# A change to a kernel

A Trainium2 kernel in Tile for eight cores. Each change is traced through the code before it is run; then its result is given, and at the end why.

## The inputs

From the reference program:

~~~python
kernel_name = 'mk_sandwich_d1_jaxref_r8_27681c'
~~~

The reference program's inputs, by name, type and shape, before any split over the cores:

~~~text
L0_attn_x: bfloat16 [16, 256, 256]
L0_attn_wq_codes: bfloat16 [256, 2048]
L0_attn_wq_scales: bfloat16 [8, 2048]
L0_attn_bq: bfloat16 [2048]
L0_attn_wk_codes: bfloat16 [256, 2048]
L0_attn_wk_scales: bfloat16 [8, 2048]
L0_attn_bk: bfloat16 [2048]
L0_attn_wv_codes: bfloat16 [256, 2048]
L0_attn_wv_scales: bfloat16 [8, 2048]
L0_attn_bv: bfloat16 [2048]
L0_attn_wo_codes: bfloat16 [2048, 256]
L0_attn_wo_scales: bfloat16 [64, 256]
L0_attn_bo: bfloat16 [256]
L0_ffn_gate_weight: bfloat16 [64, 256]
L0_ffn_Wg: bfloat16 [64, 176, 256]
L0_ffn_Wu: bfloat16 [64, 176, 256]
L0_ffn_Wd: bfloat16 [64, 256, 176]
L0_ffn_Sg: bfloat16 [352, 256]
L0_ffn_Su: bfloat16 [352, 256]
L0_ffn_Sd: bfloat16 [256, 352]
~~~

## The kernel

This version passes the check below.

~~~python
import math
import concourse.bass as bass
from concourse import mybir
from concourse.libnrt import PhysicalAddress
from concourse.masks import make_identity
from concourse.replica_groups import get_dma_mask_from_physical, logical_to_physical_core_id
FP = mybir.dt.float32
BF = mybir.dt.bfloat16
U32 = mybir.dt.uint32
I32 = mybir.dt.int32
I16 = mybir.dt.int16
ALU = mybir.AluOpType
ACT = mybir.ActivationFunctionType
AX = mybir.AxisListType
PSUM = bass.MemoryType.PSUM
DRAM = bass.MemoryType.DRAM
RG = [list(range(8))]
NH = 16
def route_to_rank0(tc, cc, sem, dst, src):
    for arm in tc.SwitchCoreId([mybir.EngineType.Pool]):
        rank = arm.logical % 8
        base = arm.logical - rank
        phys = [logical_to_physical_core_id(base + r, arm.node_id_4) for r in range(8)]
        masks = [get_dma_mask_from_physical(phys[r], phys[0]) for r in range(1, 8)]
        if rank:
            to = PhysicalAddress.from_phys(phys[0])
            cc.remote_dma(dst[:, rank - 1], src, remote_sem=sem, pid=to.pnc, routing_id=to.rid, dma_engine_mask=masks[rank - 1])
        else:
            cc.wait_inc(sem, sum(bin(m).count("1") for m in masks), acquire=[dst])
EPS = 1e-5
def input_shard_spec():
    a = ("core_a", "core_b", "hbm")
    return {
        "L0_ffn_Wg": (a, None, None),
        "L0_ffn_Wu": (a, None, None),
        "L0_ffn_Wd": (a, None, None),
    }
def kernel(tc, ins, outs):
    nc = tc.nc
    out = outs[0]
    pid = nc.partition_id()
    V, S, G, T = nc.vector, nc.scalar, nc.gpsimd, nc.tensor
    dma = nc.sync.dma_start
    x = ins["L0_attn_x"]
    SCALE = 1.0 / math.sqrt(128.0)
    with (
        tc.sbuf_pool(name="per", bufs=1) as per,
        tc.tile_pool(name="wk", bufs=2) as wk,
        tc.tile_pool(name="dr", bufs=1, space=DRAM) as dr,
    ):
        pa_cm = tc.tile_pool(name="pa", bufs=1)
        pa = pa_cm.__enter__()
        ps_cm = tc.tile_pool(name="ps", bufs=2, space=PSUM)
        ps = ps_cm.__enter__()
        def psg(shape, dt=FP, name="g"):
            return ps.tile(shape, dt, tag="g", bufs=3, name=name)
        def pss(shape, dt=FP, name="s"):
            return ps.tile(shape, dt, tag="s", bufs=2, name=name)
        xt = per.tile([128, 4, 256], BF, name="xt")
        for i2 in range(2):
            dma(
                out=xt[:, 2 * i2 : 2 * i2 + 2, :],
                in_=x[bass.ds(pid + 8 * i2, 1)].rearrange("b (t p) d -> p (b t) d", p=128),
            )
        wqkv = {n: pa.tile([128, 2, 2048], BF, name=f"w{n}") for n in "qkv"}
        scq = {n: [] for n in "qkv"}
        braw = per.tile([48, 128], BF, name="braw")
        for hg in range(4):
            cs = slice(hg * 512, hg * 512 + 512)
            for n in "qkv":
                sc = pa.tile([128, 512], BF, tag="sc", bufs=12, name="sc")
                q = nc.scalar.dma_start if hg == 0 and n != "v" else dma
                q(out=wqkv[n][:, :, cs], in_=ins[f"L0_attn_w{n}_codes"].rearrange("(p k) f -> p k f", k=2)[:, :, cs])
                sv = ins[f"L0_attn_w{n}_scales"][:, cs]
                (nc.scalar.dma_start if hg == 0 and n == "q" else dma)(out=sc[:], in_=sv.unsqueeze(1).to_broadcast([8, 16, 512]))
                scq[n].append(sc)
            if hg == 0:
                for i, n in enumerate("qkv"):
                    dma(out=braw[16 * i : 16 * i + 16], in_=ins[f"L0_attn_b{n}"].rearrange("(h d) -> h d", d=128))
        wo = per.tile([128, 16, 256], BF, name="wo")
        dma(out=wo[:], in_=ins["L0_attn_wo_codes"].rearrange("(k p) f -> p k f", p=128))
        sv = ins["L0_attn_wo_scales"].rearrange("(k b) f -> b k f", b=4)
        wosc = pa.tile([128, 16, 256], BF, name="wosc")
        for b in range(4):
            dma(out=wosc[32 * b : 32 * b + 32], in_=sv[b : b + 1].to_broadcast([32, 16, 256]))
        bo = per.tile([1, 256], BF, name="bo")
        dma(out=bo[:], in_=ins["L0_attn_bo"].rearrange("(o f) -> o f", o=1))
        gwr = per.tile([64, 256], BF, name="gwr")
        dma(out=gwr[:], in_=ins["L0_ffn_gate_weight"][:, :])
        wgT = per.tile([128, 2, 1408], BF, name="wgT")
        wuT = per.tile([128, 2, 1408], BF, name="wuT")
        wdT = per.tile([128, 2, 2048], BF, name="wdT")
        sgT = per.tile([128, 2, 352], BF, name="sgT")
        suT = per.tile([128, 2, 352], BF, name="suT")
        sdT = per.tile([128, 3, 256], BF, name="sdT")
        MD = (0, 48)
        MS = (0, 128, 224)
        dmat = nc.sync.dma_start_transpose
        for dst, n in ((sgT, "Sg"), (suT, "Su")):
            dmat(out=dst[:], in_=ins[f"L0_ffn_{n}"][:, :])
        for dst, n in ((wgT, "Wg"), (wuT, "Wu")):
            dmat(out=dst[:], in_=ins[f"L0_ffn_{n}"].rearrange("e m h -> (e m) h"))
        for i, c in enumerate(MD):
            dmat(out=wdT[:, i : i + 1, :], in_=ins["L0_ffn_Wd"].rearrange("e h m -> (e h) m")[:, c : c + 128])
        for i, c in enumerate(MS):
            dmat(out=sdT[:, i : i + 1, :], in_=ins["L0_ffn_Sd"][:, c : c + 128])
        def rstd_of(mv, n, name):
            r = wk.tile([128, n], FP, tag="rstd", name=name)
            V.tensor_scalar(r[:], mv[:, :, 1], EPS, None, ALU.add)
            G.tensor_tensor(r[:], r[:], mhalf[:, 0:n], ALU.pow)
            return r
        def normed(dst, src, mv, r):
            nm = wk.tile([128, 1], FP, tag="nm", name="nm")
            V.scalar_tensor_tensor(nm[:], mv[:, 1, 0:1], -1.0, r[:, 1:2], ALU.mult, ALU.mult)
            S.activation(dst[:, 1, :], src[:, 1, :], ACT.Identity, bias=nm[:], scale=r[:, 1:2])
            V.tensor_scalar(dst[:, 0, :], src[:, 0, :], mv[:, 0, 0:1], r[:, 0:1], ALU.subtract, ALU.mult)
        def stats(mv, i, src):
            st = wk.tile([128, 6], FP, tag="bst", bufs=4, name="bst")
            V.bn_stats(st[:], src)
            V.bn_aggr(mv[:, i, :], st[:])
        def deq(n, hg, eng):
            w = wqkv[n][:, :, hg * 512 : hg * 512 + 512]
            eng.tensor_tensor(w, w, scq[n][hg][:].unsqueeze(1).to_broadcast([128, 2, 512]), ALU.mult)
        ms = tc.manual_schedule()
        ms.__enter__()
        warm = per.tile([128, 512], BF, name="warm")
        V.memset(warm[:], 0.0)
        wp = pss([128, 512], name="wp")
        for _ in range(14):
            T.matmul(wp[:], warm[:, 0:128], warm[:], start=True, stop=True)
        mhalf = per.tile([128, 4], FP, name="mhalf")
        G.memset(mhalf[:], -0.5)
        ident = per.tile([128, 128], BF, name="ident")
        make_identity(nc, ident[:])
        xn = per.tile([128, 4, 256], BF, name="xn")
        xT = per.tile([128, 2, 512], BF, name="xT")
        mvx = []
        for b in range(2):
            mv0 = wk.tile([128, 2, 2], FP, tag="mv", name="mv0")
            for tt in range(2):
                stats(mv0, tt, xt[:, 2 * b + tt, :])
            mvx.append((mv0, rstd_of(mv0, 2, "r0")))
        for b in range(2):
            mv0, r0 = mvx[b]
            pt = psg([128, 2, 256], BF, name="xTp")
            for tt in range(2):
                t = 2 * b + tt
                V.tensor_scalar(xn[:, t, :], xt[:, t, :], mv0[:, tt, 0:1], r0[:, tt : tt + 1], ALU.subtract, ALU.mult)
                for k in range(2):
                    T.transpose(pt[:, k, tt * 128 : tt * 128 + 128], xn[:, t, :].rearrange("p (c k) -> p k c", k=2)[:, k, :], ident[:])
            S.copy(xT[:, :, b * 256 : b * 256 + 256], pt[:])
            if b == 0:
                deq("q", 0, V)
                deq("k", 0, V)
                bqk = per.tile([128, 48], FP, name="bqk")
                bt = psg([128, 48], BF, name="bTp")
                T.transpose(bt[:], braw[:], ident[0:48, 0:48])
                V.tensor_copy(bqk[:], bt[:])
                deq("v", 0, V)
        bvT = per.tile([128, 16], BF, name="bvT")
        V.tensor_copy(bvT[:], bqk[:, 32:48])
        for hg in range(1, 4):
            deq("v", hg, G)
        identf = ones = tri = onesE = pcol_i = pcol = colE = colJ = row_i = row = selE = sel = HM = colH = selX = hi_pos = row0 = ioH = ioL = jq = gtab = gown = cf = coef = allx = yd = zz = A2 = selB = allr = dmask = None
        def const_side():
            nonlocal identf, ones, tri, onesE, pcol_i, pcol, colE, colJ, row_i, row, selE, sel, HM, colH, selX, hi_pos, row0, ioH, ioL, jq, gtab, gown, cf, coef, allx, yd, zz, A2, selB, allr, dmask
            identf = per.tile([128, 128], FP, name="identf")
            make_identity(nc, identf[:])
            ones = per.tile([128, 128], BF, name="ones")
            G.memset(ones[:], 1.0)
            yield
            tri = per.tile([128, 128], BF, name="tri")
            G.affine_select(out=tri[:], in_=ones[:], pattern=[[1, 128]], compare_op=ALU.is_ge, fill=0.0, base=0, channel_multiplier=-1)
            onesE = per.tile([128, 63], BF, name="onesE")
            G.memset(onesE[:], 0.0)
            yield
            G.memset(onesE[:, 31:32], 1.0)
            pcol_i = per.tile([128, 1], I32, name="pcol_i")
            G.iota(pcol_i[:], pattern=[[0, 1]], base=0, channel_multiplier=1)
            pcol = per.tile([128, 1], FP, name="pcol")
            yield
            G.tensor_copy(pcol[:], pcol_i[:])
            dmask = per.tile([128, 1], FP, name="dmask")
            G.tensor_scalar(dmask[:], pcol[:], 79.5, None, ALU.is_gt)
            def fiota(name, shape, pattern, base=0, dt=FP, rr=None, **kw):
                t = per.tile(shape, dt, name=name)
                G.iota(t[:] if rr is None else t[:].rearrange(rr, **kw), pattern=pattern, base=base, channel_multiplier=0, allow_small_or_imprecise_dtypes=True)
                return t
            colE = fiota("colE", [128, 128], [[0, 16], [1, 8]], rr="p (q e) -> p q e", e=8)
            colJ = fiota("colJ", [128, 128], [[1, 16], [0, 8]], rr="p (q e) -> p q e", e=8)
            row_i = per.tile([128, 2], I32, name="row_i")
            yield
            V.tensor_scalar(row_i[:, 0:1], pcol_i[:], 7, None, ALU.bitwise_and)
            V.tensor_scalar(row_i[:, 1:2], pcol_i[:], 3, None, ALU.logical_shift_right)
            row = per.tile([128, 2], FP, name="row")
            G.tensor_copy(row[:], row_i[:])
            yield
            selE = per.tile([128, 128], BF, name="selE")
            V.tensor_scalar(selE[:], colE[:], row[:, 0:1], None, ALU.is_equal)
            sel = per.tile([128, 128], BF, name="sel")
            V.scalar_tensor_tensor(sel[:], colJ[:], row[:, 1:2], selE[:], ALU.is_gt, ALU.mult)
            yield
            HM = per.tile([96, 12, 8], BF, name="HM")
            colH = fiota("colH", [96, 96], [[1, 12], [0, 8]], rr="p (q e) -> p q e", e=8)
            V.tensor_scalar(HM[:].rearrange("p a b -> p (a b)"), colH[:], row[0:96, 1:2], None, ALU.is_equal)
            yield
            selX = per.tile([96, 8, 8], BF, name="selX")
            V.tensor_copy(selX[:], selE[0:96, 0:8].unsqueeze(1).to_broadcast([96, 8, 8]))
            hi_pos = per.tile([96, 1], FP, name="hi_pos")
            V.tensor_scalar(hi_pos[:], row[0:96, 1:2], 0.5, None, ALU.is_gt)
            yield
            V.tensor_scalar(selX[:, 0, :], selX[:, 0, :], hi_pos[:], None, ALU.mult)
            row0 = per.tile([96, 1], FP, name="row0")
            V.tensor_scalar(row0[:], pcol[0:96], 0.5, None, ALU.is_lt)
            ioH = fiota("ioH", [128, 96], [[1, 12], [0, 8]], dt=I16, rr="p (q e) -> p q e", e=8)
            yield
            ioL = fiota("ioL", [128, 64], [[1, 8], [0, 8]], dt=I16, rr="p (q e) -> p q e", e=8)
            jq = [fiota(f"jq{hb}", [128, 16, 64], [[128, 16], [0, 64]], base=128 + 2048 * hb, dt=BF) for hb in range(2)]
            gtab = fiota("gtab", [32, 8, 4], [[2, 8], [16, 2], [1, 2]], rr="p r (a b) -> p r a b", b=2)
            gown = per.tile([32, 4], FP, name="gown")
            V.tensor_copy(gown[:].rearrange("p (o f) -> p o f", o=1), gtab[:, bass.ds(pid, 1), :])
            yield
            cf = per.tile([32, 4], BF, name="cf")
            V.tensor_scalar(cf[:], gown[:], pcol[0:32], None, ALU.is_gt)
            coef = per.tile([32, 4, 128], BF, name="coef")
            G.tensor_copy(coef[:], cf[:].unsqueeze(2).to_broadcast([32, 4, 128]))
            yield
            allx = dr.tile([4224, 320], BF, name="allx")
            yd = dr.tile([4224, 256], BF, name="yd")
            zz = per.tile([128, 320], BF, name="zz")
            G.memset(zz[:], 0.0)
            yield
            dma(out=allx[0:128, :], in_=zz[:])
            dma(out=yd[:].rearrange("(a p) f -> p a f", p=128), in_=zz[:, 0:256].unsqueeze(1).to_broadcast([128, 33, 256]))
            selB = per.tile([8, 8, 96], BF, name="selB")
            G.tensor_copy(selB[:], ident[0:8, 0:8].unsqueeze(2).to_broadcast([8, 8, 96]))
            allr = [per.tile([128, 7, 2, 256], BF, name=f"allr{i2}") for i2 in range(2)]
            for a in allr:
                G.memset(a[:], 0.0)
            A2 = per.tile([8, 96], FP, name="A2")
            G.memset(A2[:], 0.0)
            yield
        oT = per.tile([128, NH, 512], BF, name="oT")
        qk_t = {}
        v_t = {}
        on_t = {}
        vvs = [pa.tile([128, 2, 4, 132], BF, name=f"vv{i}") for i in range(3)]
        for vv in vvs:
            V.memset(vv[:, :, :, 128:129], 1.0)
        def qk_head(b, hg, j):
            if j == 0:
                qk_t[b, hg] = pa.tile([128, 2, 4, 256], BF, tag="qk", bufs=3, name="qk")
            h = hg * 4 + j
            p = psg([128, 2, 256])
            for i, n in enumerate("qk"):
                for k in range(2):
                    T.matmul(p[:, i, :], wqkv[n][:, k, h * 128 : h * 128 + 128], xT[:, k, b * 256 : b * 256 + 256], start=(k == 0), stop=(k == 1))
            for i in range(2):
                if i == 1 and j % 2 == 1:
                    V.tensor_scalar(qk_t[b, hg][:, i, j, :], p[:, i, :], bqk[:, 16 * i + h : 16 * i + h + 1], None, ALU.add)
                else:
                    S.activation(qk_t[b, hg][:, i, j, :], p[:, i, :], ACT.Identity, bias=bqk[:, 16 * i + h : 16 * i + h + 1])
        def v_tile(b, hg, tt):
            if tt == 0:
                v_t[b, hg] = vvs[(b * 4 + hg) % 3]
            t = 2 * b + tt
            p = psg([128, 512])
            for k in range(2):
                T.matmul(p[:], xT[:, k, t * 128 : t * 128 + 128], wqkv["v"][:, k, hg * 512 : hg * 512 + 512], start=(k == 0), stop=(k == 1))
            V.tensor_copy(v_t[b, hg][:, tt, :, 0:128], p[:].rearrange("p (h d) -> p h d", d=128))
        def qkv(b, hg):
            return [lambda j=j: qk_head(b, hg, j) for j in range(4)] + [lambda tt=tt: v_tile(b, hg, tt) for tt in range(2)]
        def scores(b, hg, jp):
            pT = pa.tile([128, 2, 2, 256], BF, tag="pT", bufs=3, name="pT")
            qk = qk_t[b, hg]
            for jj in range(2):
                sp = pss([128, 2, 256], name="sp")
                for kt in range(2):
                    T.matmul(sp[:, kt, :], qk[:, 1, jp * 2 + jj, kt * 128 : kt * 128 + 128], qk[:, 0, jp * 2 + jj, :], start=True, stop=True)
                S.activation(pT[:, jj], sp[:], ACT.Exp, scale=SCALE)
            return pT
        def av(b, hg, jp, pT, qt):
            vt = v_t[b, hg]
            if jp == 0 and qt == 0:
                on_t[b, hg] = wk.tile([128, 2, 4, 128], BF, tag="on", bufs=2, name="on")
            on = on_t[b, hg]
            op = ps.tile([128, 2, 129], FP, tag="o", bufs=2, name="op")
            for jj in range(2):
                for kt in range(2):
                    T.matmul(op[:, jj, :], pT[:, jj, kt, qt * 128 : qt * 128 + 128], vt[:, kt, jp * 2 + jj, 0:129], start=(kt == 0), stop=(kt == 1))
            rec = recs[b][:, (hg * 2 + jp) * 2 + qt]
            V.reciprocal(rec, op[:, :, 128:129])
            V.tensor_tensor(on[:, qt, jp * 2 : jp * 2 + 2, :], op[:, :, 0:128], rec.to_broadcast([128, 2, 128]), ALU.mult)
        recs = [per.tile([128, 16, 2, 1], FP, name=f"recs{b}") for b in range(2)]
        def row_sums_safe(b):
            rv = recs[b][:].rearrange("p u j o -> p (u j o)")
            lo = wk.tile([128, 32], FP, tag="glo", bufs=1, name="glo")
            V.tensor_scalar(lo[:], rv, 1e25, None, ALU.is_lt)
            okb = wk.tile([128, 32], BF, tag="gok", bufs=1, name="gok")
            V.scalar_tensor_tensor(okb[:], rv, 1e-30, lo[:], ALU.is_gt, ALU.mult)
            yield
            op = psg([1, 32], name="okp")
            T.matmul(op[:], ones[:, 0:1], okb[:], start=True, stop=True)
            okn = wk.tile([1, 1], FP, tag="gokn", bufs=1, name="gokn")
            V.tensor_reduce(okn[:], op[:], AX.X, ALU.add)
            V.tensor_copy(oki[b][:], okn[:])
            yield
        oki = [per.tile([1, 1], I32, name=f"oki{b}") for b in range(2)]
        qkf = pa.tile([128, 2, 256], BF, name="qkf")
        vf = pa.tile([128, 2, 132], BF, name="vf")
        nm = pa.tile([128, 2], FP, name="nmf")
        pf = pa.tile([128, 256], FP, name="pf")
        pfT = pa.tile([128, 2, 128], BF, name="pfT")
        recq = pa.tile([128, 1], FP, name="recf")
        onf = pa.tile([128, 128], FP, name="onf")
        def redo(b):
            ok = nc.values_load(oki[b][0:1, 0:1], engines=GE, min_val=0, max_val=4096)
            with tc.If(ok != 4096):
                bank = ap_t[b][:].rearrange("p a f -> p (a f)")
                cb = b * 256
                with tc.For_i(0, NH, iteration_sync="reg_based") as h:
                    V.memset(vf[:, :, 128:129], 1.0)
                    for i, n in enumerate("qk"):
                        for k in range(2):
                            T.matmul(bank[:, i * 256 : i * 256 + 256], wqkv[n][:, k, bass.ds(h * 128, 128)], xT[:, k, cb : cb + 256], start=(k == 0), stop=(k == 1))
                    for i in range(2):
                        V.tensor_scalar(qkf[:, i, :], bank[:, i * 256 : i * 256 + 256], bqk[:, bass.ds(h + 16 * i, 1)], None, ALU.add)
                    for kt in range(2):
                        for k in range(2):
                            T.matmul(bank[:, kt * 128 : kt * 128 + 128], xT[:, k, cb + kt * 128 : cb + kt * 128 + 128], wqkv["v"][:, k, bass.ds(h * 128, 128)], start=(k == 0), stop=(k == 1))
                    V.tensor_copy(vf[:, :, 0:128], bank[:, 0:256].rearrange("p (a f) -> p a f", a=2))
                    for qt in range(2):
                        T.matmul(bank[:, 0:256], qkf[:, 0, qt * 128 : qt * 128 + 128], qkf[:, 1, :], start=True, stop=True)
                        V.tensor_reduce(nm[:, 0:1], bank[:, 0:256], AX.X, ALU.max)
                        V.tensor_scalar(nm[:, 1:2], nm[:, 0:1], -SCALE, None, ALU.mult)
                        S.activation(pf[:], bank[:, 0:256], ACT.Exp, scale=SCALE, bias=nm[:, 1:2])
                        for kt in range(2):
                            T.transpose(bank[:, kt * 128 : kt * 128 + 128], pf[:, kt * 128 : kt * 128 + 128], identf[:])
                        V.tensor_copy(pfT[:].rearrange("p a f -> p (a f)"), bank[:, 0:256])
                        for kt in range(2):
                            T.matmul(bank[:, 0:129], pfT[:, kt, :], vf[:, kt, 0:129], start=(kt == 0), stop=(kt == 1))
                        V.reciprocal(recq[:], bank[:, 128:129])
                        V.tensor_scalar(onf[:], bank[:, 0:128], recq[:], None, ALU.mult)
                        T.transpose(bank[:, 0:128], onf[:], identf[:])
                        c0 = cb + qt * 128
                        V.tensor_copy(oT[:, bass.ds(h, 1), c0 : c0 + 128].rearrange("p o f -> p (o f)"), bank[:, 0:128])
                oproj(b, 0, NH)
        GE = mybir.ALL_ENGINES
        def otr(b, hg):
            on = on_t[b, hg]
            for qt in range(2):
                tp = psg([128, 4, 128], BF, name="oTp")
                for j in range(4):
                    T.transpose(tp[:, j, :], on[:, qt, j, :], ident[:])
                c0 = b * 256 + qt * 128
                (S.copy if qt == 0 or (b, hg) >= (1, 2) else V.tensor_copy)(oT[:, hg * 4 : hg * 4 + 4, c0 : c0 + 128], tp[:])
        zrow = per.tile([1, 512], BF, name="zrow")
        V.memset(zrow[:], 0.0)
        bo2 = per.tile([1, 2, 2, 256], BF, name="bo2")
        def out_bias():
            pb_ = psg([1, 256], name="bvo")
            for h in range(NH):
                T.matmul(pb_[:], bvT[:, h : h + 1], wo[:, h, :], start=(h == 0), stop=(h == NH - 1))
            bf = wk.tile([1, 2, 256], FP, tag="bf", bufs=1, name="bf")
            V.tensor_tensor(bf[:, 0, :], pb_[:], bo[:], ALU.add)
            V.tensor_copy(bo2[:, 0, 0, :], bf[:, 0, :])
            V.tensor_tensor(bf[:, 1, :], bf[:, 0, :], bo2[:, 0, 0, :], ALU.subtract)
            V.tensor_copy(bo2[:, 1, 0, :], bf[:, 1, :])
            V.tensor_copy(bo2[:, :, 1, :], bo2[:, :, 0, :])
        ap_t = {}
        def oproj(b, h0, h1):
            if h0 == 0:
                if b not in ap_t:
                    ap_t[b] = ps.tile([128, 2, 256], FP, tag="ap", bufs=1, name="ap")
                T.matmul(ap_t[b][:].rearrange("p a f -> p (a f)"), ones[0:1, :], zrow[:], start=True, stop=False)
            for h in range(h0, h1):
                for tt in range(2):
                    t = 2 * b + tt
                    T.matmul(ap_t[b][:, tt, :], oT[:, h, t * 128 : t * 128 + 128], wo[:, h, :], start=False, stop=False)
            if h1 == NH:
                for i in range(2):
                    T.matmul(ap_t[b][:].rearrange("p a f -> p (a f)"), ones[0:1, :], bo2[:, i].rearrange("p a f -> p (a f)"), start=False, stop=(i == 1))
        x1 = per.tile([128, 4, 256], FP, name="x1")
        xw = per.tile([128, 4, 320], BF, name="xw")
        xbT = per.tile([128, 2, 512], BF, name="xbT")
        mask = per.tile([128, 4, 64], BF, name="mask")
        wts = per.tile([128, 4, 64], FP, name="wts")
        gT = per.tile([128, 2, 64], FP, name="gT")
        mall = [per.tile([128, 8, 128], BF, name=f"mall{b}") for b in range(2)]
        def gate_weights():
            gst = wk.tile([64, 6], FP, tag="gst", name="gst")
            V.bn_stats(gst[:], gwr[:])
            gmv = wk.tile([64, 2], FP, tag="gmv", name="gmv")
            V.bn_aggr(gmv[:], gst[:])
            gwc = wk.tile([64, 256], FP, tag="gwc", bufs=1, name="gwc")
            V.tensor_scalar(gwc[:], gwr[:], gmv[:, 0:1], None, ALU.subtract)
            yield
            pt = psg([128, 2, 64], FP, name="gTp")
            for k in range(2):
                T.transpose(pt[:, k, :], gwc[:, k * 128 : k * 128 + 128], identf[0:64, 0:64])
            S.copy(gT[:], pt[:])
        def post(b):
            t0 = 2 * b
            ts = slice(t0, t0 + 2)
            p = ap_t[b]
            mv = wk.tile([128, 2, 2], FP, tag="mv", name="mv")
            for tt in range(2):
                stats(mv, tt, p[:, tt, :])
            r = rstd_of(mv, 2, "ra")
            yield
            normed(x1[:, ts, :], p, mv, r)
            for tt in range(2):
                V.tensor_add(x1[:, t0 + tt, :], x1[:, t0 + tt, :], xt[:, t0 + tt, :])
            yield
            xfT = wk.tile([128, 2, 256], FP, tag="xfT", bufs=1, name="xfT")
            pt = psg([128, 2, 256], FP, name="x1Tp")
            for k in range(2):
                for tt in range(2):
                    T.transpose(pt[:, k, tt * 128 : tt * 128 + 128], x1[:, t0 + tt, k * 128 : k * 128 + 128], identf[:])
            S.copy(xfT[:], pt[:])
            yield
            mv2 = wk.tile([128, 2, 2], FP, tag="mv2", name="mv2")
            for tt in range(2):
                stats(mv2, tt, x1[:, t0 + tt, :])
            r2 = rstd_of(mv2, 2, "rb")
            yield
            lg = psg([128, 2, 64], name="lg")
            for tt in range(2):
                for k in range(2):
                    T.matmul(lg[:, tt, :], xfT[:, k, tt * 128 : tt * 128 + 128], gT[:, k, :], start=(k == 0), stop=(k == 1))
            nmx = wk.tile([128, 2], FP, tag="nmx", name="nmx")
            V.tensor_reduce(nmx[:], lg[:], AX.X, ALU.max, negate=True)
            V.tensor_tensor(nmx[:], nmx[:], r2[:], ALU.mult)
            yield
            ex = wk.tile([128, 2, 64], FP, tag="ex", name="ex")
            sm = wk.tile([128, 2], FP, tag="sm", name="sm")
            for tt in range(2):
                S.activation(ex[:, tt, :], lg[:, tt, :], ACT.Exp, bias=nmx[:, tt : tt + 1], scale=r2[:, tt : tt + 1], accum_out=sm[:, tt : tt + 1])
            yield
            gm = wk.tile([128, 2, 8], FP, tag="gm", name="gm")
            V.tensor_reduce(gm[:], ex[:].rearrange("p t (g e) -> p t g e", e=8), AX.X, ALU.max)
            gs = wk.tile([128, 2, 8], FP, tag="gs", name="gs")
            gk = wk.tile([128, 2, 8], FP, tag="gk", name="gk")
            for tt in range(2):
                V.max(gs[:, tt, :], gm[:, tt, :])
            V.tensor_tensor(gk[:], gm[:], gs[:, :, 2:3].to_broadcast([128, 2, 8]), ALU.is_ge)
            em = wk.tile([128, 2, 64], FP, tag="em", name="em")
            V.tensor_tensor(
                em[:].rearrange("p t (g e) -> p t g e", e=8), ex[:].rearrange("p t (g e) -> p t g e", e=8),
                gk[:].unsqueeze(3).to_broadcast([128, 2, 8, 8]), ALU.mult,
            )
            es = wk.tile([128, 2, 8], FP, tag="es", name="es")
            for tt in range(2):
                V.max(es[:, tt, :], em[:, tt, :])
            V.tensor_tensor(mask[:, ts, :], em[:], es[:, :, 5:6].to_broadcast([128, 2, 64]), ALU.is_ge)
            with tc.collective(replica_groups=RG, shared_outs=[mall[b][:]], sems=1) as cc:
                (rsem,) = cc.sems
                inc = cc.remote_dma_broadcast_einops(mall[b][:], mask[:, ts, :].rearrange("p t e -> p (t e)"), remote_sem=rsem, repeat="R p f -> S p R f")
                cc.wait_inc(rsem, inc, acquire=[mall[b][:]])
            E = G if b == 0 else V
            rs = wk.tile([128, 2], FP, tag="rs", name="rs")
            V.reciprocal(rs[:], sm[:])
            E.tensor_tensor(wts[:, ts, :], ex[:], mask[:, ts, :], ALU.mult)
            E.tensor_tensor(wts[:, ts, :], wts[:, ts, :], rs[:].unsqueeze(2).to_broadcast([128, 2, 64]), ALU.mult)
            E.tensor_copy(xw[:, ts, 256:320], wts[:, ts, :])
            for tt in range(2):
                E.tensor_scalar(xw[:, t0 + tt, 0:256], x1[:, t0 + tt, :], mv2[:, tt, 0:1], r2[:, tt : tt + 1], ALU.subtract, ALU.mult)
            ax = allx[128 + b * 2048 : 128 + b * 2048 + 2048, :].rearrange("(r i p) f -> r i p f", r=8, i=2)
            with tc.collective(replica_groups=RG, shared_outs=[ax], sems=1) as cc:
                (rsem,) = cc.sems
                inc = cc.remote_dma_broadcast_einops(ax, xw[:, ts, :], remote_sem=rsem, repeat="R p i f -> S R i p f")
                cc.wait_inc(rsem, inc, acquire=[ax])
            yield
            pt = psg([128, 2, 256], BF, name="xbTp")
            for k in range(2):
                for tt in range(2):
                    T.transpose(pt[:, k, tt * 128 : tt * 128 + 128], xw[:, t0 + tt, k * 128 : k * 128 + 128], ident[:])
            S.copy(xbT[:, :, b * 256 : b * 256 + 256], pt[:])
            yield
        totB = [per.tile([128, 128], BF, name=f"totB{hb}") for hb in range(2)]
        A = [per.tile([96, 2, 12, 8], BF, name=f"A{hb}") for hb in range(2)]
        lv = [per.tile([128, 8], FP, name=f"lv{hb}") for hb in range(2)]
        def route(hb):
            m8 = wk.tile([128, 16, 8], BF, name="m8", tag="m8", bufs=1)
            V.tensor_copy(m8[:], mall[hb][:].rearrange("p r (i e) -> p (r i) e", e=64)[:, :, bass.ds(pid * 8, 8)])
            m8f = m8[:].rearrange("p q e -> p (q e)")
            pp = psg([128, 128], name="totp")
            T.matmul(pp[:], m8f, ones[:], start=True, stop=True)
            V.tensor_copy(totB[hb][:], pp[:])
            yield
            pos = psg([128, 128], name="pos")
            T.matmul(pos[:], tri[:], m8f, start=True, stop=False)
            if hb == 1:
                T.matmul(pos[:], totB[0][:], selE[:], start=False, stop=False)
            T.matmul(pos[:], totB[hb][:], sel[:], start=False, stop=True)
            yield
            code = wk.tile([128, 3, 128], I16, name="code", tag="code", bufs=1)
            V.tensor_tensor(code[:, 0, :], pos[:], m8f, ALU.mult)
            V.tensor_scalar(code[:, 1, :], code[:, 0, :], 3, None, ALU.logical_shift_right)
            V.tensor_scalar(code[:, 2, :], code[:, 0, :], 7, None, ALU.bitwise_and)
            yield
            H = wk.tile([128, 16, 12, 8], BF, name="H", tag="H", bufs=1)
            L = wk.tile([128, 16, 2, 64], BF, name="L", tag="L", bufs=1)
            Lo = wk.tile([128, 16, 64], BF, name="Lo", tag="Lo", bufs=1)
            V.tensor_tensor(
                Lo[:].rearrange("p q (l e) -> p q l e", e=8),
                code[:, 2, :].rearrange("p (q e) -> p q e", e=8).unsqueeze(2).to_broadcast([128, 16, 8, 8]),
                ioL[:].rearrange("p (h e) -> p h e", e=8).unsqueeze(1).to_broadcast([128, 16, 8, 8]), ALU.is_equal,
            )
            yield
            V.tensor_tensor(
                H[:], code[:, 1, :].rearrange("p (q e) -> p q e", e=8).unsqueeze(2).to_broadcast([128, 16, 12, 8]),
                ioH[:].rearrange("p (h e) -> p h e", e=8).unsqueeze(1).to_broadcast([128, 16, 12, 8]), ALU.is_equal,
            )
            V.tensor_scalar(L[:, :, 0, :], Lo[:], pcol[:], None, ALU.mult)
            V.tensor_tensor(L[:, :, 1, :], jq[hb][:], Lo[:], ALU.mult)
            yield
            tk = psg([96, 2, 64], name="tk")
            for q in range(16):
                T.matmul(
                    tk[:].rearrange("p a b -> p (a b)"), H[:, q].rearrange("p a b -> p (a b)"), L[:, q].rearrange("p a b -> p (a b)"),
                    start=(q == 0), stop=(q == 15),
                )
            yield
            tkm = wk.tile([96, 2, 8, 8], FP, name="tkm", tag="tkm", bufs=1)
            V.tensor_tensor(
                tkm[:], tk[:].rearrange("p a (l e) -> p a l e", e=8),
                selX[:].unsqueeze(1).to_broadcast([96, 2, 8, 8]), ALU.mult,
            )
            tr = wk.tile([96, 2, 8], FP, name="tr", tag="tr")
            V.tensor_reduce(tr[:], tkm[:], AX.X, ALU.add)
            V.tensor_tensor(
                A[hb][:], tr[:].unsqueeze(2).to_broadcast([96, 2, 12, 8]),
                HM[:].unsqueeze(1).to_broadcast([96, 2, 12, 8]), ALU.mult,
            )
            yield
        def latest(hb):
            mv = mall[hb][:].rearrange("p r (i e) -> p (r i) e", e=64)[:, :, bass.ds(pid * 8, 8)]
            mq = wk.tile([128, 16, 8], FP, name="mq", tag="mq", bufs=1)
            V.tensor_tensor(mq[:], mv, jq[hb][:, :, 0:8], ALU.mult)
            V.tensor_reduce(lv[hb][:], mq[:].rearrange("p q e -> p e q"), AX.X, ALU.max)
        units = [(b, hg, jp) for b in range(2) for hg in range(4) for jp in range(2)]
        order = [(b, hg) for b in range(2) for hg in range(4)]
        pTs = {}
        side = []
        def advance(n=1):
            for _ in range(n):
                while side:
                    try:
                        next(side[0])
                        break
                    except StopIteration:
                        side.pop(0)
        p0 = post(0)
        r0 = route(0)
        def side0():
            for n in range(7):
                next(p0)
                yield
                if n in (1, 3):
                    yield
            yield
            yield
            for n in range(3):
                next(r0)
                yield
        for i, f in enumerate(qkv(0, 0)):
            f()
            if i == 1:
                deq("q", 1, V)
            if i == 3:
                deq("k", 1, V)
        side.append(const_side())
        todo = []
        for u in range(18):
            if u < 16:
                b, hg, jp = units[u]
                if jp == 0:
                    n = u // 2 + 1
                    todo = qkv(*order[n]) if n < 8 else []
                pTs[u] = scores(b, hg, jp)
                if todo:
                    todo[0 if jp == 0 else 2]()
                    todo[4 + jp]()
            if u in (9, 17):
                safe = row_sums_safe(u // 16)
                next(safe)
            if u >= 3 and u % 2 == 1:
                otr(*order[(u - 3) // 2])
            if u in (9, 17):
                next(safe)
            advance()
            if 1 <= u < 17:
                av(*units[u - 1], pTs[u - 1], 0)
            if u < 16 and todo:
                todo[1 if jp == 0 else 3]()
            if 1 <= u < 17:
                av(*units[u - 1], pTs[u - 1], 1)
            if u >= 3 and u % 2 == 1:
                ob_, ohg = order[(u - 3) // 2]
                if u == 13:
                    oproj(1, 0, 8)
                elif u != 11:
                    oproj(ob_, 4 * ohg, 4 * ohg + 4)
            if u in (0, 2):
                deq("q", u // 2 + 2, V)
                deq("k", u // 2 + 2, V)
            if 2 <= u < 6:
                c = u - 2
                V.tensor_tensor(wo[:, 4 * c : 4 * c + 4], wo[:, 4 * c : 4 * c + 4], wosc[:, 4 * c : 4 * c + 4], ALU.mult)
            if u == 6:
                out_bias()
            if u == 7:
                gws = gate_weights()
                next(gws)
            if u == 8:
                next(gws, None)
            if u == 9:
                advance(100)
            if u == 10:
                redo(0)
                side.append(side0())
            advance()
            if u in (2, 3):
                advance(2)
        advance(100)
        redo(1)
        tbl = per.tile([1, 1], FP, name="tbl")
        V.memset(tbl[:], 0.0)
        p1 = post(1)
        next(p1)
        pa_cm.__exit__(None, None, None)
        pb_cm = tc.tile_pool(name="pb", bufs=1, reuse_waits="tile")
        pb = pb_cm.__enter__()
        hs = pb.tile([128, 3, 512], BF, name="hs")
        muls = []
        def mul(n=1):
            for _ in range(n):
                dst, sg, p = muls.pop(0)
                V.tensor_tensor(dst, sg[:], p[:, 1, :], ALU.mult)
        def shared(b):
            for m in range(3):
                p = pss([128, 2, 256], name="sgu")
                for a, w in enumerate((sgT, suT)):
                    for k in range(2):
                        T.matmul(p[:, a, :], w[:, k, MS[m] : MS[m] + 128], xbT[:, k, b * 256 : b * 256 + 256], start=(k == 0), stop=(k == 1))
                sg = pb.tile([128, 256], FP, tag="ssg", name="ssg", bufs=2)
                S.activation(sg[:], p[:, 0, :], ACT.Silu)
                muls.append((hs[:, m, b * 256 : b * 256 + 256], sg, p))
                yield
        yps = [None, None]
        def down(i2):
            yps[i2] = [ps.tile([128, 256], FP, tag="os"[i2], bufs=2, name="yp") for _ in range(2)]
            for tt in range(2):
                t = 2 * i2 + tt
                for m in range(3):
                    T.matmul(yps[i2][tt][:], hs[:, m, t * 128 : t * 128 + 128], sdT[:, m, :], start=(m == 0), stop=False)
        def totals():
            tq = pss([32, 64], name="tq")
            for q in range(32):
                hb, j = q // 16, q % 16
                mq = mall[hb][:].rearrange("p r (i e) -> p (r i) e", e=64)
                T.matmul(tq[:], onesE[:, 31 - q : 63 - q], mq[:, j, :], start=(q == 0), stop=(q == 31))
            tqs = pb.tile([32, 64], BF, name="tqs")
            V.tensor_copy(tqs[:], tq[:])
            return tqs
        woT = pb.tile([64, 512], BF, name="woT")
        def overflow(tqs):
            po = pss([128, 4, 64], name="po")
            for t in range(4):
                T.matmul(po[:, t, :], coef[:, t, :], tqs[:], start=True, stop=False)
                T.matmul(po[:, t, :], tri[:], mask[:, t, :], start=False, stop=True)
            wov = pb.tile([128, 4, 64], BF, name="wov")
            V.scalar_tensor_tensor(wov[:].rearrange("p t e -> p (t e)"), po[:].rearrange("p t e -> p (t e)"), 95.5, wts[:].rearrange("p t e -> p (t e)"), ALU.is_gt, ALU.mult)
            pt = pss([64, 512], BF, name="woTp")
            for t in range(4):
                T.transpose(pt[:, t * 128 : t * 128 + 128], wov[:, t, :], ident[:])
            S.copy(woT[:], pt[:])
        next(r0)
        next(p1)
        next(p1)
        next(p1)
        next(r0)
        next(p1)
        next(r0)
        next(p1)
        S.activation(tbl[:], tbl[:], ACT.Silu)
        next(p0)
        next(p1)
        sh0, sh1 = shared(0), shared(1)
        next(sh0)
        next(sh0)
        mul(2)
        next(sh0)
        for _ in r0:
            pass
        r1 = route(1)
        next(r1)
        next(r1)
        next(r1)
        next(p1)
        next(r1)
        next(sh1)
        next(r1)
        latest(0)
        mul(2)
        next(r1)
        next(sh1)
        latest(1)
        for _ in r1:
            pass
        nE = psg([8, 1], name="nEp")
        T.matmul(nE[:], selE[:, 0:8], totB[0][:, 0:1], start=True, stop=False)
        T.matmul(nE[:], selE[:, 0:8], totB[1][:, 0:1], start=False, stop=True)
        V.tensor_max(lv[0][:], lv[0][:], lv[1][:])
        V.tensor_scalar(lv[0][:], lv[0][:], pcol[:], None, ALU.add)
        lvT = psg([8, 128], name="lvT")
        T.transpose(lvT[:], lv[0][:], identf[:])
        lm = pb.tile([8, 1], FP, name="lm")
        V.tensor_reduce(lm[:], lvT[:], AX.X, ALU.max)
        V.scalar_tensor_tensor(A2[:, 0:1], nE[:], 95.5, lm[:], ALU.is_gt, ALU.mult)
        ixp = psg([96, 2, 8], name="ixp")
        for g in range(2):
            for hb in range(2):
                for a in range(2):
                    T.matmul(ixp[:, g, :], A[hb][:, a].rearrange("p a b -> p (a b)"), selE[0:96, 0:8], start=(hb == 0 and a == 0), stop=(g == 0 and hb == 1 and a == 1))
        T.matmul(ixp[:, 1, :], A2[:], identf[0:8, 0:8], start=False, stop=True)
        e1 = pb.tile([96, 8], FP, name="e1")
        V.scalar_tensor_tensor(e1[:], ixp[:, 1, :], 0.5, pcol[0:96].to_broadcast([96, 8]), ALU.is_lt, ALU.mult)
        idx = pb.tile([96, 2, 8], U32, name="idx")
        V.tensor_tensor(idx[:, 1, :], ixp[:, 1, :], e1[:], ALU.add)
        gts = []
        for e in range(8):
            gt = pb.tile([96, 320], BF, tag="gt", bufs=8, name="gt")
            G.indirect_dma_start(out=gt[:], out_offset=None, in_=allx[:], in_offset=bass.IndirectOffsetOnAxis(ap=idx[:, 1, e : e + 1], axis=0), bounds_check=4223, oob_is_err=False)
            gts.append(gt)
        r8p = psg([8, 2, 96], name="r8p")
        for hb in range(2):
            T.matmul(r8p[:].rearrange("p a f -> p (a f)"), selE[0:96, 0:8], A[hb][:].rearrange("p a b c -> p (a b c)"), start=(hb == 0), stop=(hb == 1))
        rows8 = pb.tile([8, 2, 96], BF, name="rows8")
        V.tensor_copy(rows8[:], r8p[:])
        own = pb.tile([96, 8], FP, name="own")
        V.tensor_copy(own[:], ixp[:, 0, :])
        mul(1)
        V.tensor_scalar(wdT[:, 1, :], wdT[:, 1, :], dmask[:], None, ALU.mult)
        V.memset(sdT[0:32, 2, :], 0.0)
        R16 = pb.tile([96, 8, 96], I16, name="R16")
        for h in range(2):
            rp = psg([96, 4, 96], name="rp")
            for e in range(4):
                for a in range(2):
                    T.matmul(rp[:, e, :], selB[:, h * 4 + e, :], rows8[:, a, :], start=(a == 0), stop=(a == 1))
            S.copy(R16[:, h * 4 : h * 4 + 4, :], rp[:])
        lt = pb.tile([64, 256], BF, name="lt")
        ob = pb.tile([96, 8, 256], BF, name="ob")
        wt8 = pb.tile([96, 8], FP, name="wt8")
        scattered = []
        xeTs, acs = {}, {}
        def exp_in(e):
            pt = psg([128, 2, 96], BF, name="geT")
            for k in range(2):
                T.transpose(pt[:, k, :], gts[e][:, k * 128 : k * 128 + 128], ident[0:96, 0:96])
            xeTs[e] = pb.tile([128, 2, 96], BF, tag="xeT", bufs=3, name="xeT")
            V.tensor_copy(xeTs[e][:], pt[:])
            V.tensor_scalar(wt8[:, e : e + 1], gts[e][:, 256:320].rearrange("p (g j) -> p g j", j=8)[:, bass.ds(pid, 1), e], row0[:], None, ALU.max)
        def exp_mid(e):
            gu = pss([128, 2, 2, 96], name="gu")
            for a, w in ((0, wgT), (1, wuT)):
                for m in range(2):
                    for k in range(2):
                        T.matmul(gu[:, a, m, :], w[:, k, e * 176 + MD[m] : e * 176 + MD[m] + 128], xeTs[e][:, k, :], start=(k == 0), stop=(k == 1))
            sg = pb.tile([128, 2, 96], FP, tag="sg", bufs=3, name="sg")
            S.activation(sg[:], gu[:, 0], ACT.Silu)
            acs[e] = pb.tile([128, 2, 96], BF, tag="ac", bufs=3, name="ac")
            V.tensor_tensor(acs[e][:], sg[:], gu[:, 1], ALU.mult)
        def exp_out(e):
            dp = psg([96, 256], name="dp")
            for m in range(2):
                T.matmul(dp[:], acs[e][:, m, :], wdT[:, m, e * 256 : e * 256 + 256], start=(m == 0), stop=(m == 1))
            S.activation(ob[:, e, :], dp[:], ACT.Copy, scale=wt8[:, e : e + 1])
            src = ob[:, e, :]
            if e:
                mp = ps.tile([96, 256], FP, tag="ap", bufs=1, name="mp")
                for f in range(e):
                    T.matmul(mp[:], D[f][:, e - f - 1, :], ob[:, f, :], start=(f == 0), stop=(f == e - 1))
                om = pb.tile([96, 256], BF, tag="om", bufs=7, name="om")
                V.tensor_tensor(om[:], mp[:], ob[:, e, :], ALU.add)
                src = om[:]
            st = G.indirect_dma_start(out=yd[:], out_offset=bass.IndirectOffsetOnAxis(ap=idx[:, 0, e : e + 1], axis=0), in_=src, in_offset=None, bounds_check=4223, oob_is_err=False)
            if scattered:
                tc.declare_no_dep(st.ins, group="scatter", reason="disjoint rows")
            tc.add_to_no_dep_group("scatter", st.ins)
            scattered.append(st.ins)
        ya = [pb.tile([128, 8, 2, 256], BF, name=f"ya{i2}") for i2 in range(2)]
        def push(cc, sem, i2):
            ysrc = yd[128 + i2 * 2048 : 128 + i2 * 2048 + 2048, :].rearrange("(s i p) f -> s i p f", s=8, i=2)
            return cc.remote_dma_broadcast_einops(ya[i2][:], ysrc, remote_sem=sem, rearrange="R S i p f -> S p R i f")
        dup = pb.tile([96, 8], FP, name="dup")
        V.memset(dup[:], 0.0)
        D = [pb.tile([96, 7 - e, 96], BF, name=f"D{e}") for e in range(7)]
        def find(e):
            V.tensor_scalar(D[e][:], R16[:, e + 1 :, :], own[:, e : e + 1], 0.0, ALU.is_equal, ALU.add, accum_out=dup[:, e : e + 1])
        find(0)
        find(1)
        exp_in(0)
        find(2)
        find(3)
        exp_in(1)
        exp_mid(0)
        for e in range(4, 7):
            find(e)
        V.scalar_tensor_tensor(own[:], dup[:], 0.5, own[:], ALU.is_lt, ALU.mult)
        V.tensor_scalar(dup[:], own[:], 0.5, 16384.0, ALU.is_lt, ALU.mult)
        V.tensor_tensor(idx[:, 0, :], own[:], dup[:], ALU.add)
        for i in range(10):
            if 2 <= i < 8:
                exp_in(i)
            if 2 <= i < 9:
                exp_mid(i - 1)
            if i >= 2:
                exp_out(i - 2)
        for _ in sh1:
            pass
        mul(1)
        tqs = totals()
        overflow(tqs)
        down(0)
        down(1)
        res = pb.tile([128, 4, 256], BF, name="res")
        with tc.collective(replica_groups=RG, shared_outs=[*(a[:] for a in allr), *(a[:] for a in ya), lt[:]], sems=5) as cc:
            inc = cc.remote_dma_broadcast_einops(lt[:], ob[0:1, :, :], remote_sem=cc.sems[4], repeat="R p e f -> S (R e) (p f)")
            cc.wait_inc(cc.sems[4], inc, acquire=[lt[:]])
            fence = G.memset(wt8[0:1, 0:1], 0.0)
            for ins_ in scattered:
                tc.add_manual_dep(fence.ins, ins_.name, mybir.DependencyInfo(mybir.DependencyClass.Sync, mybir.DependencyReason.DATA), reason="all rows written")
            tc.declare_fence(fence.ins, group="scatter")
            for i2 in range(2):
                inc = push(cc, cc.sems[2 + i2], i2)
                cc.wait_inc(cc.sems[2 + i2], inc, acquire=[ya[i2][:]])
            for i2 in range(2):
                yp = yps[i2]
                pr = pb.tile([128, 2, 2, 256], BF, name=f"pr{i2}")
                V.tensor_add(pr[:], ya[i2][:, 4:6], ya[i2][:, 6:8])
                for tt in range(2):
                    t = 2 * i2 + tt
                    T.matmul(yp[tt][:], woT[:, t * 128 : t * 128 + 128], lt[:], start=False, stop=False)
                    for rr in range(4):
                        T.matmul(yp[tt][:], ident[:], ya[i2][:, rr, tt, :], start=False, stop=False)
                    for rr in range(2):
                        T.matmul(yp[tt][:], ident[:], pr[:, rr, tt, :], start=False, stop=(rr == 1))
                mv = wk.tile([128, 2, 2], FP, tag="mv", name="mvy")
                for tt in range(2):
                    stats(mv, tt, yp[tt][:])
                r = rstd_of(mv, 2, "ry")
                yn = pb.tile([128, 2, 256], FP, tag="yn", name="yn", bufs=2)
                nm = wk.tile([128, 1], FP, tag="nm", name="nm")
                V.scalar_tensor_tensor(nm[:], mv[:, 1, 0:1], -1.0, r[:, 1:2], ALU.mult, ALU.mult)
                S.activation(yn[:, 1, :], yp[1][:], ACT.Identity, bias=nm[:], scale=r[:, 1:2])
                V.tensor_scalar(yn[:, 0, :], yp[0][:], mv[:, 0, 0:1], r[:, 0:1], ALU.subtract, ALU.mult)
                for tt in range(2):
                    t = 2 * i2 + tt
                    V.tensor_add(res[:, t, :], yn[:, tt, :], x1[:, t, :])
                ar = allr[i2][:]
                for hf in range(2):
                    dma(out=out[8 * i2, hf * 128 : hf * 128 + 128, :], in_=res[:, 2 * i2 + hf, :])
                route_to_rank0(tc, cc, cc.sems[i2], ar, res[:, 2 * i2 : 2 * i2 + 2, :])
                for hf in range(2):
                    dma(out=out[8 * i2 + 1 : 8 * i2 + 8, hf * 128 : hf * 128 + 128, :].rearrange("r p d -> p r d"), in_=ar[:, :, hf, :])
        ms.__exit__(None, None, None)
        ps_cm.__exit__(None, None, None)
        pb_cm.__exit__(None, None, None)
~~~

## The check

Each version is built for the chip and then run in the instruction-level simulator with its race detector on. The run must end, and the outputs must be finite and agree with the reference within bounds. A version can fail by a data race, a semaphore race, a deadlock, NaN or inf, wrong values, a read of memory that it has not written, or a refusal by the build. The simulator fills memory that was never written with NaN and refuses most reads of bytes that still belong to an earlier tile. Tile gives a tile its slot at its first write; tiles of one tag take their slots in the order in which the code first writes them, while other ready work may be reordered; a deadlock over slots is found when the kernel is built. The race detector takes semaphore waits and drains, with what follows from them, as order. Queue order serves between TensorE's matmuls and transposes, except in the row-tile case below; on another engine it does not order a compute instruction's write after an earlier compute instruction's read, whatever the distance. It also counts as data races, when nothing orders them, two engines on one PSUM bank and 32-partition quadrant, reads included; two matmuls from different row tiles of one tiling mode into one bank and quadrant; and two Pool instructions in which different Q7 cores both read or both write the same 16 partitions, the cores being counted from each operand's start partition. A wait on an engine's compute instruction covers its earlier compute instructions. Most reads of SBUF or PSUM bytes last written under another tensor's name are refused, padding included.

## Change 1, to the kernel above

~~~diff
--- before.py
+++ after.py
@@ -125,9 +125,11 @@
         ms.__enter__()
         warm = per.tile([128, 512], BF, name="warm")
         V.memset(warm[:], 0.0)
-        wp = pss([128, 512], name="wp")
-        for _ in range(14):
-            T.matmul(wp[:], warm[:, 0:128], warm[:], start=True, stop=True)
+        def spin(n):
+            wp = psg([128, 512], name="wp")
+            for _ in range(n):
+                T.matmul(wp[:], warm[:, 0:128], warm[:], start=True, stop=True)
+        spin(14)
         mhalf = per.tile([128, 4], FP, name="mhalf")
         G.memset(mhalf[:], -0.5)
         ident = per.tile([128, 128], BF, name="ident")
@@ -140,7 +142,7 @@
             for tt in range(2):
                 stats(mv0, tt, xt[:, 2 * b + tt, :])
             mvx.append((mv0, rstd_of(mv0, 2, "r0")))
-        for b in range(2):
+        def norm_in(b):
             mv0, r0 = mvx[b]
             pt = psg([128, 2, 256], BF, name="xTp")
             for tt in range(2):
@@ -149,14 +151,15 @@
                 for k in range(2):
                     T.transpose(pt[:, k, tt * 128 : tt * 128 + 128], xn[:, t, :].rearrange("p (c k) -> p k c", k=2)[:, k, :], ident[:])
             S.copy(xT[:, :, b * 256 : b * 256 + 256], pt[:])
-            if b == 0:
-                deq("q", 0, V)
-                deq("k", 0, V)
-                bqk = per.tile([128, 48], FP, name="bqk")
-                bt = psg([128, 48], BF, name="bTp")
-                T.transpose(bt[:], braw[:], ident[0:48, 0:48])
-                V.tensor_copy(bqk[:], bt[:])
-                deq("v", 0, V)
+        norm_in(0)
+        deq("q", 0, V)
+        deq("k", 0, V)
+        bqk = per.tile([128, 48], FP, name="bqk")
+        bt = psg([128, 48], BF, name="bTp")
+        T.transpose(bt[:], braw[:], ident[0:48, 0:48])
+        V.tensor_copy(bqk[:], bt[:])
+        spin(4)
+        deq("v", 0, V)
         bvT = per.tile([128, 16], BF, name="bvT")
         V.tensor_copy(bvT[:], bqk[:, 32:48])
         for hg in range(1, 4):
@@ -570,6 +573,7 @@
                 deq("q", 1, V)
             if i == 3:
                 deq("k", 1, V)
+        norm_in(1)
         side.append(const_side())
         todo = []
         for u in range(18):
@@ -800,6 +804,8 @@
         D = [pb.tile([96, 7 - e, 96], BF, name=f"D{e}") for e in range(7)]
         def find(e):
             V.tensor_scalar(D[e][:], R16[:, e + 1 :, :], own[:, e : e + 1], 0.0, ALU.is_equal, ALU.add, accum_out=dup[:, e : e + 1])
+        down(0)
+        spin(4)
         find(0)
         find(1)
         exp_in(0)
@@ -824,7 +830,6 @@
         mul(1)
         tqs = totals()
         overflow(tqs)
-        down(0)
         down(1)
         res = pb.tile([128, 4, 256], BF, name="res")
         with tc.collective(replica_groups=RG, shared_outs=[*(a[:] for a in allr), *(a[:] for a in ya), lt[:]], sems=5) as cc:
@@ -839,6 +844,8 @@
                 cc.wait_inc(cc.sems[2 + i2], inc, acquire=[ya[i2][:]])
             for i2 in range(2):
                 yp = yps[i2]
+                if i2 == 0:
+                    spin(8)
                 pr = pb.tile([128, 2, 2, 256], BF, name=f"pr{i2}")
                 V.tensor_add(pr[:], ya[i2][:, 4:6], ya[i2][:, 6:8])
                 for tt in range(2):
~~~

### Trace

1. The diff, hunk by hunk.
 - `wp` becomes `spin(n)`. It writes `psg([128, 512], name="wp")` (tag `g`, bufs 3) instead of tag `s`, and `spin(14)` runs at the old place.
 - `for b in range(2)` becomes `norm_in(b)`, touching `xn`, `xT`, a `g` tile and the tiles in `mvx`.
 - `norm_in(0)`, the dequantisations and the bias transpose are unrolled, with `spin(4)` before `deq("v", 0, V)`.
 - `norm_in(1)` moves behind the six pieces of `qkv(0, 0)`.
 - `down(0)` (tag `o`, two banks) moves before `find(0)`, followed by `spin(4)`.
 - The old `down(0)` after `overflow(tqs)` goes.
 - `spin(8)` enters the collective block before `pr0`.

2. PSUM budget. Tag `g` has 3 banks, `s` 2, `o` 2 and `ap` 1, which makes 8. `wp` is 512 fp32, or 2048 bytes, exactly one bank. The largest `g` tile was already `psg([128, 512])` in `v_tile`, so no slot grows. SBUF gains nothing.

3. Legality of the spin operands. `warm[:, 0:128]` is bf16 [128, 128] and `warm[:]` is [128, 512], with output [128, 512] in one bank. Each matmul is `start=True, stop=True`, so a repeat overwrites. `warm` is filled by `V.memset(warm[:], 0.0)` under its own name. It lives in `per`, which stays open to the end of the kernel, and no other tile there carries that name. The reads in `spin(8)` therefore still see its zeros.

4. Does an unread `wp` hold its slot for ever? Its only accessors are its matmuls, so its release depends on TensorE alone. First `g` tiles in written order: `wp`(14), `xTp` for b=0, `bTp`, `wp`(4), then `qk_head` j=0. The fourth tile needs one of three slots back. The first `wp` needs only matmuls that precede it in the TensorE queue, and the others need `S.copy(xT...)` and `V.tensor_copy(bqk[:], bt[:])`. Both of those are written before `spin(4)` and depend on nothing after it. No cycle forms here.

5. Does `qkv(0, 0)` read columns that `norm_in(1)` has not yet written? `qk_head(0, 0, j)` reads `xT[:, k, b * 256 : b * 256 + 256]`, columns 0:256. `v_tile(0, 0, tt)` has t = 0, 1, so it reads 0:128 and 128:256. All come from `norm_in(0)`. The first b=1 piece is `order[4]`, reached through `n = u // 2 + 1` at u = 6. `norm_in(1)` is written before u = 0, so columns 256:512 are filled in time. `redo(1)` is later still.

6. Do the inputs of `norm_in(1)` survive the move? `mvx[1]` holds a `mv` tile and an `rstd` tile, each with bufs 2. Two of each were first written by the statistics loop, so both slots are occupied. The next writer of either tag is `post(0)`, first advanced by `side0` after u = 10, long after `norm_in(1)`. `nm`, `bst` and the rest are not involved. `xt` and `ident` are not rewritten.

7. Queue order around the move. On VectorE, `norm_in(1)` follows the `vv` memsets, `deq("q", 1, V)`, `deq("k", 1, V)` and two `v_tile` copies. None of these waits on anything in `norm_in(1)`. Its transposes wait for `xn` tiles t = 2, 3, and `S.copy` waits for the transposes. Its `g` tile follows six `g` tiles drained by `S.activation` and `V.tensor_copy` written before it. `bqk` is still bound at kernel level, since the unrolled block is not inside a function, so `qk_head` and `bvT` find it. The loop variable `b` is rebound in the `u` loop before it is used.

8. Does `down(0)` read complete `hs` columns? It reads `hs[:, m, t * 128 ...]` for t = 0, 1 and m = 0..2, columns 0:256. The `muls` list runs thus: two `next(sh0)`, `mul(2)` pops m = 0, 1; the third `next(sh0)` and one `next(sh1)` follow; the next `mul(2)` pops sh0 m = 2 and sh1 m = 0. All three b=0 products are therefore written before the later `mul(1)`, and that precedes the new place. The last `mul(1)` writes columns 256:512, disjoint from this read.

9. Is `sdT` in its final state? `MS = (0, 128, 224)` overlaps 32 rows in piece 2, which `V.memset(sdT[0:32, 2, :], 0.0)` zeroes. That line stands before the `R16` loop, thus before `down(0)`; Tile tracks the write and orders the matmul after it. No double count arises.

10. Are the two `o` banks free, and do they stay untouched? Their earlier users are the `op` tiles in `av`, last read by `V.reciprocal` and `V.tensor_tensor` at u = 16. In the expert loop `geT` and `dp` take `g`, `gu` takes `s` and `mp` takes `ap`; nothing takes `o`. `down(1)` takes `s` after the last `pss` tiles, `tq`, `po` and `woTp`, as before.

11. Can the open accumulation be disturbed during the ten expert iterations? `down(0)` starts with `start=(m == 0)` and leaves `stop=False`. The Trainium skill's PSUM page says that a starting matmul clears bits only over its own 2 KiB bank and the quadrants it writes. Each `yp` tile is padded to a whole bank. `spin(4)`, `spin(8)` and the experts start groups in other banks, so the later `start=False` matmuls from `ya` add to the sum.

12. `spin(4)` after `down(0)`. The preceding `g` tiles are `ixp`, `r8p` and the two `rp`. Their readers (`e1`, `idx`, `own`, `rows8`, the two `S.copy` into `R16`) are all written earlier, so a slot comes back before `geT`. At `spin(8)` the preceding `g` tiles are the last `dp` tiles, read by `S.activation(ob[:, e, :], ...)`. Is a bank conflict possible with that reader? The slot is granted only after its tile's accessors finish, so Tile supplies the wait. Following matmuls into a spun bank are TensorE after TensorE, which that page says land in issue order; `warm` uses the whole 128-row array, so the spins do not alternate between row tiles.

13. Semaphores. No `remote_dma`, `wait_inc` or fence line moves. `spin(8)` adds only TensorE work between `push` and `pr0`, and no remote event depends on it. Removing the old `down(0)` removes no wait that another line used: `overflow` and `down(1)` take their data from `tqs`, `coef`, `tri`, `mask`, `wts`, `ident`, `hs` and `sdT`, all still tracked.

14. Weighing. No fault was found. The riskiest new access is the pair of `o` accumulators held open across the expert loop; it is closed by `"os"[i2]` giving tag `o`, which no expert tile uses, with all `hs` columns 0:256 already multiplied. The forecast is that the version passes with unchanged results.

Verdict before the run: it passes the check (chance of passing: 93 in 100).

### Result

The version passed the check.

## Why change 1 passed

A near version deadlocked:

~~~text
concourse.bass_interp.DeadlockException: Deadlock detected!
Tile wp_2231 (needed by I-2232, InstMatmult from kernel.py::131) is waiting for a slot of tag 's' of pool 'ps' (bufs=2); all of that tag's slots are held by yp_2213, yp_2214.
If the tiles on a line above must be live at the same time, raise bufs= for their tag or give some of them another tag.
Core 0, ins I-2233, InstMatmult from kernel.py::131 deadlocked waiting for instruction I-2232, InstMatmult from kernel.py::131 to start in instruction I-2233
Core 0, ins I-2234, InstMatmult from kernel.py::131 deadlocked waiting for instruction I-2233, InstMatmult from kernel.py::131 to start in instruction I-2234
[cut]
~~~

From that version to this one:

~~~diff
--- before.py
+++ after.py
@@ -127,5 +127,5 @@
         V.memset(warm[:], 0.0)
         def spin(n):
-            wp = pss([128, 512], name="wp")
+            wp = psg([128, 512], name="wp")
             for _ in range(n):
                 T.matmul(wp[:], warm[:, 0:128], warm[:], start=True, stop=True)
~~~

The likeliest place to break was `spin(8)`, written in the collective block under `if i2 == 0`. By then `down(1)` has opened its two `yp` tiles under `"os"[i2]`, which for i2 = 1 is tag `s` with bufs 2. Both `s` slots stay held until the i2 = 1 pass has added its matmuls and `stats`, `S.activation` and `V.tensor_scalar` have read the tiles.

The near version drew `wp` from `pss`, a third `s` tile. Its message says `wp_2231` waits for tag `s`, with all slots held by `yp_2213, yp_2214`. It does not name the call, but only `spin(8)` is written after `down(1)`. The matmuls that must finish those `yp` tiles stand behind the spin's matmuls in the TensorE code order, so the wait could never end.

Here `wp = psg([128, 512], name="wp")` takes tag `g`, bufs 3. The last three `g` tiles before it are the `dp` tiles of `exp_out(5)`, `exp_out(6)` and `exp_out(7)`, each read by an `S.activation` written earlier, so a slot returns. The deciding rule comes from the code and the message: a tile's wait has no end when every slot of its tag is held by a tile whose remaining accesses stand behind the waiting tile's own in an engine's order that `tc.manual_schedule()` fixes, as here.

On a chip. No chip run of this version is shown, and a pass in the simulator leaves that open.

The trace in hindsight. The forecast was right. Step 12 decided it: it took the spins' slots from tag `g` and named the `S.activation` on `dp` as the release before `spin(8)`. Step 10 placed `down(1)` in tag `s` but did not say that its two tiles fill that tag during the spin, which is what the near run shows. Step 14 ranked the open `o` accumulators as the riskiest access, while the near version broke over slots at `spin(8)`. Step 6 is loose, since the `advance()` at the end of the u = 10 pass already starts `post(0)`, still long after `norm_in(1)`, and step 7 leaves out the `V.tensor_scalar` that also reads the `g` tiles of the odd heads. The pass settles, for the simulator, the moved `norm_in(1)` of steps 5 to 7 and the early `down(0)` of steps 8 to 11. No step rested on left-out lines.

To carry over. When an added PSUM tile takes a pool tag, list the tiles of that tag still live at that point and check that at least one slot's last access is written before the new tile's first write. Accumulators left open under a shared tag, as `down(1)` leaves two in `s`, count as live until their final reads.
